# A change to a kernel

A Trainium2 kernel in Tile. Each change is traced through the code before it is run; then its result is given, and at the end why.

## The inputs

From the reference program:

~~~python
kernel_name = 'mk_decoder_preln_d4_seqx_r8_7e2dc1'
~~~

The reference program's inputs, by name, type and shape:

~~~text
x: float32 [4, 256, 128]
ctx_1024: float32 [4, 256, 128]
itok_BxS_0_511: int32 [4, 256]
L0_attn_W_Q: float32 [8, 128, 16]
L0_attn_W_K: float32 [8, 128, 16]
L0_attn_W_V: float32 [8, 128, 16]
L0_attn_W_G: float32 [128, 128]
L0_attn_W_O: float32 [128, 128]
L0_attn_gn_weight: float32 [128]
L0_attn_gn_bias: float32 [128]
L0_xattn_w_q: float32 [128, 128]
L0_xattn_w_kv: float32 [128, 16]
L0_xattn_w_concat: float32 [128, 128]
L0_ffn_router_w: float32 [16, 128]
L0_ffn_gate_up_proj: float32 [16, 128, 256]
L0_ffn_down_proj: float32 [16, 128, 128]
L0_ffn_shared_gate_w: float32 [512, 128]
L0_ffn_shared_up_w: float32 [512, 128]
L0_ffn_shared_down_w: float32 [128, 512]
L1_attn_q: float32 [128]
L1_attn_k: float32 [128]
L1_attn_log_decay: float32 [16]
L1_attn_norm_weight: float32 [128]
L1_attn_o_w: float32 [128, 128]
L1_xattn_w_kv_comp: float32 [128, 32]
L1_xattn_w_q_down: float32 [128, 48]
L1_xattn_w_q_up: float32 [48, 1024]
L1_xattn_w_q_rope: float32 [48, 1024]
L1_xattn_w_k_up: float32 [32, 1024]
L1_xattn_w_k_rope: float32 [32, 64]
L1_xattn_w_v_up: float32 [32, 1024]
L1_xattn_w_out: float32 [1024, 128]
L1_ffn_router_indices: int32 [256, 2]
L1_ffn_routing_weights: float32 [256, 8]
L1_ffn_gate_up_proj: float32 [8, 128, 256]
L1_ffn_gate_up_proj_bias: float32 [8, 256]
L1_ffn_down_proj: float32 [8, 128, 128]
L1_ffn_down_proj_bias: float32 [8, 128]
L2_attn_Wq: float32 [128, 128]
L2_attn_bq: float32 [128]
L2_attn_Wk: float32 [128, 128]
L2_attn_bk: float32 [128]
L2_attn_Wv: float32 [128, 128]
L2_attn_bv: float32 [128]
L2_attn_Wo: float32 [128, 128]
L2_attn_bo: float32 [128]
L2_xattn_Wq: float32 [128, 128]
L2_xattn_bq: float32 [128]
L2_xattn_Wk: float32 [128, 128]
L2_xattn_bk: float32 [128]
L2_xattn_Wv: float32 [128, 128]
L2_xattn_bv: float32 [128]
L2_xattn_Wo: float32 [128, 128]
L2_xattn_bo: float32 [128]
L2_ffn_ln1_w: float32 [128]
L2_ffn_ln1_b: float32 [128]
L2_ffn_w1: float32 [512, 128]
L2_ffn_b1: float32 [512]
L2_ffn_ln2_w: float32 [512]
L2_ffn_ln2_b: float32 [512]
L2_ffn_w2: float32 [128, 512]
L2_ffn_b2: float32 [128]
L3_attn_Wq: float32 [128, 1024]
L3_attn_bq: float32 [1024]
L3_attn_Wk: float32 [128, 1024]
L3_attn_bk: float32 [1024]
L3_attn_Wv: float32 [128, 1024]
L3_attn_bv: float32 [1024]
L3_attn_Wo: float32 [1024, 128]
L3_attn_bo: float32 [128]
L3_xattn_Wq: float32 [128, 128]
L3_xattn_bq: float32 [128]
L3_xattn_Wk: float32 [128, 128]
L3_xattn_bk: float32 [128]
L3_xattn_Wv: float32 [128, 128]
L3_xattn_bv: float32 [128]
L3_xattn_ln_g: float32 [128]
L3_xattn_ln_b: float32 [128]
L3_xattn_Wo: float32 [128, 128]
L3_xattn_bo: float32 [128]
L3_ffn_shared_up: float32 [512, 128]
L3_ffn_shared_gate: float32 [512, 128]
L3_ffn_shared_down: float32 [128, 512]
L3_ffn_routed_up: float32 [7, 512, 128]
L3_ffn_routed_gate: float32 [7, 512, 128]
L3_ffn_routed_down: float32 [7, 128, 512]
L3_ffn_router_w: float32 [7, 128]
~~~

## The kernel

This version passes the check below. Parts that the changes do not touch are left out, as marked.

~~~python
import math
from contextlib import ExitStack
import numpy as np
import concourse.bass as bass
import concourse.tile as tile
from concourse import mybir
from concourse._compat import with_exitstack
from concourse.ap import dram_disjoint_views
from concourse.masks import make_causal_mask, make_identity
F32 = mybir.dt.float32
F32R = mybir.dt.float32r
BF16 = mybir.dt.bfloat16
# ... lines 13 to 17 left out
P = 128
# ... lines 19 to 22 left out
TILES0, TILES3 = 19, 14
class Slab:
    def __init__(self):
        self.cols, self.at, self.parts = 0, {}, []
# ... lines 27 to 29 left out
        self.at[name] = (self.cols, a.shape)
# ... lines 31 to 37 left out
    def view(self, t, name):
        c, shape = self.at[name]
# ... lines 40 to 59 left out
def rows(v):
    return np.broadcast_to(np.asarray(v).reshape(1, -1), (P, np.asarray(v).size))
# ... lines 62 to 83 left out
def turn_table():
    half = 32
    step = np.arange(-255, 258)[:, None] - np.arange(3)[None, :]
    ang = step[:, :, None] * (1.0 / 10000.0 ** (np.arange(half) / half))[None, None, :]
    cos, sin = np.cos(ang), np.sin(ang)
    t = np.stack([np.concatenate([cos, cos], axis=2), np.concatenate([-sin, sin], axis=2)], axis=1)
    return t.reshape(len(step), 384).astype(np.float32)
def windows(c):
    z = np.zeros((B, 2, D), np.float32)
    c = np.concatenate([z, np.asarray(c), z], axis=1)
    return np.concatenate([c[:, 2 - j : 260 - j] for j in range(3)], axis=2).reshape(B * (S + 2), 3 * D)
def alibi_slopes():
    start = 2.0 ** (-(2.0 ** (-(math.log2(16) - 3))))
    return np.array([start * start**i for i in range(16)], np.float64)
def pack(a):
# ... lines 99 to 105 left out
    v = np.zeros((P, 8, 32), np.float32)
# ... lines 107 to 127 left out
    q.add("lo", np.tile((np.arange(32) == 9) * 1.0, 4).reshape(P, 1))
# ... lines 129 to 132 left out
    slope = alibi_slopes().reshape(4, 4) * math.sqrt(8.0)
    for g in range(4):
        al[:, 2 * g : 2 * g + 2, g] = 1.0
        al[:, 8:10, g] = -slope[g][:, None, None] * np.arange(S)
# ... lines 137 to 139 left out
    m.add("iota", rows(np.arange(32)))
    m.add("full", rows(P * np.arange(4)))
    for n in (4, 8):
        m.add(f"first{n}", rows(np.arange(64) % n > 0))
# ... lines 144 to 147 left out
    m.add("bo3", rows(a["L3_attn_bo"]))
# ... lines 149 to 167 left out
    q.add("t", np.arange(P)[:, None] + P * (np.arange(8) % 2)[None, :] - 255)
    q = s["L1X"] = Slab()
    q.add("qd", a["L1_xattn_w_q_down"])
    g = np.zeros((96, 16, 48), np.float32)
# ... lines 172 to 192 left out
    for n in ("attn", "xattn"):
# ... lines 194 to 200 left out
        q.add("bv", rows(a[f"L2_{n}_bv"]))
        q.add("o", a[f"L2_{n}_Wo"])
        q.add("bo", rows(a[f"L2_{n}_bo"]))
    q = s["L2F"] = Slab()
    for n in ("b1", "ln2_w", "ln2_b"):
        q.add(n, rows(a["L2_ffn_" + n]))
    q = s["L2Fw"] = Slab()
    q.add("w1", a["L2_ffn_w1"].T)
    q.add("w2", by_group(np.ascontiguousarray(a["L2_ffn_w2"].T)).reshape(P, 512))
    for n in ("ln1_w", "ln1_b", "b2"):
        q.add(n, rows(a["L2_ffn_" + n]))
# ... lines 212 to 218 left out
    for x in "qkvo":
        q.add(x, a[f"L3_xattn_W{x}"].T)
        q.add("b" + x, rows(a[f"L3_xattn_b{x}"]))
# ... lines 222 to 233 left out
    plain = {
        "L0G": np.ascontiguousarray(rows_of(gu[:, :, :P], gu[:, :, P:], a["L0_ffn_down_proj"])),
        "L3G": np.ascontiguousarray(rows_of(g3, u3, d3)),
        "x": a["x"],
        "ctxT": np.ascontiguousarray(a["ctx_1024"].reshape(B * S, D).T),
# ... lines 239 to 244 stand in the diff
def name_of(t):
    return t.tensor.name.split("#")[0]
class Clock:
    WINDOW, FULL = 3.4, 2900
    def __init__(self):
        self.free = dict.fromkeys(("pe", "dve", "act", "pool", "sp", "dma"), 0.0)
        self.written, self.read, self.used, self.before, self.turns, self.full = {}, {}, {}, {}, {}, {}
# ... lines 252 to 254 left out
    def left(self, kind, i):
        name = self.last.get((kind, i))
        return math.inf if name in self.held or name in self.unread else self.used.get(name, 0.0)
# ... lines 258 to 272 left out
    def tile(self, t, pool, tag, bufs):
        turns = self.turns.setdefault((pool, tag), [])
        if len(turns) >= bufs:
            self.before[t.tensor.name] = turns[-bufs]
        turns.append(t.tensor.name)
# ... lines 278 to 286 left out
    def length(self, unit, op, out, ins, at, summed):
        n = max(int(np.prod(a.shape[1:])) for a in (out, *ins))
        if unit == "pe":
            n = int(np.prod(ins[1].shape[1:]))
            passes = 1 if ins[1].dtype != F32 else 2 if op == "transpose" else 4
            rows, cols = ins[0].shape[0], out.shape[0]
            w = int(at / self.WINDOW)
            self.full[w] = self.full.get(w, 0.0) + n * passes * rows * cols / P / P
            t = max(n, 64) * passes * 0.00042 * 1.1
            t *= {32: 0.6, 64: 0.64}.get(rows, 1.0) * {32: 0.38, 64: 0.8}.get(cols, 1.0)
# ... lines 297 to 309 left out
        if unit == "act":
            return 0.19 + (0.00081 if F32R != out.dtype else 0.0014) * n + 0.2 * summed
# ... lines 312 to 316 left out
    def add(self, unit, op, args, kw):
# ... lines 318 to 325 left out
        if "accum_out" in kw:
            outs.append(kw["accum_out"])
        ins = [a for a in aps if all(a is not o for o in outs)]
        assert not self.gone & {a.tensor.name for a in aps}, [a.tensor.name for a in aps]
        at = self.free[unit]
        for a in ins:
            at = max(at, self.ready(a) + 0.1)
        for o in outs:
            name = name_of(o)
            if name in self.before:
                at = max(at, self.used.get(self.before[name], 0.0) + 0.1)
                self.gone.add(self.before.pop(name))
            if unit != "pe":
                at = max(at, *(self.read.get(n, 0.0) for n in self.names(o)))
        if "dma_start" in op:
            at += 0.96 if unit == "pool" else 0.37 if unit == "act" else 0.07
            self.free[unit] = at
            t = min(int(np.prod(a.shape)) for a in (outs[0], ins[0])) * 4 / 190e3
            at = self.free["dma"] = max(at, self.free["dma"]) + t
            at += 2.0
        else:
            at += self.length(unit, op, outs[0], ins, at, len(outs) > 1)
            self.free[unit] = at
        for o in outs:
            for n in self.names(o):
                self.written[n] = self.used[n] = at
        for a in ins:
            self.unread.discard(name_of(a))
            for n in self.names(a):
                self.used[n], self.read[n] = max(at, self.used.get(n, 0.0)), max(at, self.read.get(n, 0.0))
class Timed:
# ... lines 357 to 365 left out
    def fill(self, out):
        bank = self.clock.lift(out)
        if bank is not None:
            one, many = self.filler
            for _ in range(10):
# ... lines 371 to 378 left out
class Threads:
    def __init__(self, clock):
        self.clock, self.live = clock, []
    def start(self, gen, side=None):
        self.live.append([self.clock.free["pe"], (), gen, side])
        if side is not None:
            side.live += 1
    def when(self, t):
        at = t[0]
        for need in t[1]:
            if isinstance(need, bass.AP):
                at = max(at, self.clock.ready(need))
            elif isinstance(need, Side):
                at = math.inf if need.live else at
            elif callable(need):
                at = max(at, need())
            else:
                at = max(at, t[0] + need)
# ... lines 397 to 417 left out
def tile_decoder(ctx: ExitStack, tc: tile.TileContext, slabs, dram, out):
# ... lines 419 to 423 left out
    const = ctx.enter_context(tc.tile_pool(name="const", bufs=1))
    wts = ctx.enter_context(tc.tile_pool(name="wts", bufs=SLOTS))
    work = ctx.enter_context(tc.tile_pool(name="work", bufs=1))
    small = ctx.enter_context(tc.tile_pool(name="small", bufs=2))
    far = ctx.enter_context(tc.tile_pool(name="far", bufs=1, space=bass.MemoryType.DRAM))
    psum = ctx.enter_context(tc.tile_pool(name="psum", bufs=2, space=bass.MemoryType.PSUM))
    def evac(o, i):
        if clock.free["dve"] < clock.free["act"]:
            nc.vector.tensor_copy(o, i)
        else:
            nc.scalar.copy(o, i)
# ... lines 435 to 438 left out
    class Weights:
        def __init__(self, name, tile, cuts=()):
            self.slab, self.t = slabs[name], tile
            n = self.slab.cols
            for c0, c1 in zip((0, *cuts), (*cuts, n)):
                nc.sync.dma_start(self.t[:, c0:c1], dram[name][:, c0:c1])
        def __getitem__(self, name):
            return self.slab.view(self.t, name)
# ... lines 447 to 449 left out
    class Ring:
        def __init__(self, hf, order, more):
            self.hf, self.order, self.got, self.n = hf, order, {}, 0
            self.free, self.ids, self.users = set(), {}, {}
            self.before = {}
            for names, count in (([n for n in order if n not in more], SLOTS), (list(more), 2)):
                for i, name in enumerate(names):
# ... lines 457 to 459 left out
        def pump(self):
            while self.n < len(self.order):
                name = self.order[self.n]
                gathered = name[:3] in ("L0G", "L3G")
                if self.before[name] not in (None, *self.free) or (gathered and name[:3] not in self.ids):
                    break
                if name in self.more:
                    if not late:
                        assert "keys" in shared
                        late.append(const.tile([P, 2, 1536], F32, tag="late", name="late"))
                    t = late[0][:, self.more.index(name) % 2, :]
                else:
                    dtype = F32R if name == "al" else F32
                    t = wts.tile([P, SLOT], dtype, tag=f"wts{self.hf}", name=f"w_{name}_{self.hf}")
                    clock.tile(t, "wts", self.hf, SLOTS)
                if gathered:
                    self.gather(name, t)
                else:
                    cuts = (slabs[name].at["V"][0],) if name == "L0A" else ()
                    t = t if name == "al" else Weights(name, t, cuts)
                self.got[name] = t
                self.n += 1
        def gather(self, name, t):
            ids, k = self.ids[name[:3]], int(name[3:])
            n = 4 if name[:3] == "L0G" else 1
            cols = 1536 // n
            for i in range(n * k, min(n * k + n, ids.shape[1])):
                row = nc.sync.value_load(ids[0:1, i : i + 1], min_val=0, max_val=dram[name[:3]].shape[0] - P)
                nc.sync.dma_start(t[:, cols * (i - n * k) :][:, :cols], dram[name[:3]][bass.ds(row, P), :])
# ... lines 489 to 491 left out
        def __getitem__(self, name):
            assert name in self.got, name
            return self.got[name]
        def there(self, *names):
            return lambda: 0.0 if all(name in self.got for name in names) else math.inf
# ... lines 497 to 504 left out
    for hf in range(2):
        for of, shape in ((ys, [P, 4, P]), (yTs, [P, 512])):
            n = "y" if of is ys else "yT"
            of.append(const.tile(shape, F32, tag=f"{n}{hf}", name=f"{n}{hf}"))
            clock.split.add(name_of(of[-1]))
        t = const.tile([P, 4, P], F32, tag=f"x{hf}", name=f"x{hf}")
        clock.split.add(name_of(t))
        nc.sync.dma_start(t, dram["x"][2 * hf : 2 * hf + 2].rearrange("b (c p) d -> p (b c) d", p=P))
        xs.append(t)
    segi = const.tile([P, 8], I32, tag="segi", name="segi")
    first_half = ["L0A", "L0TQ", "L0TK", "C8", "L0X"]
    first_half += ["L0F4"] + [f"L0G{i}" for i in range(5)]
# ... lines 517 to 519 left out
    routed3 = [f"L3G{i}" for i in range(TILES3)]
    shared = {}
    rings = [
        Ring(0, first_half + ["L3F7"] + routed3, []),
        Ring(1, ["L1K"] + [n for n in first_half if n not in alone] + routed3 + ["L3F7"], [n for i, n in enumerate(routed3) if i % 5 > 2]),
    ]
    nc.sync.dma_start(segi, dram["seg"])
    wM, wX = kept("M"), kept("L1X")
    ctxT = const.tile([P, B * S], F32, tag="ctxT", name="ctxT")
    nc.sync.dma_start(ctxT, dram["ctxT"])
# ... lines 530 to 546 left out
    nc.vector.tensor_tensor(earlier, upper, ident, ALU.subtract)
    mhalf = const.tile([P, 1], F32, tag="mhalf", name="mhalf")
    nc.gpsimd.memset(mhalf, -0.5)
    places = [far.tile([P * TILES0, P], F32, tag=f"places{hf}", name=f"places{hf}") for hf in range(2)]
    results = [far.tile([P * TILES0, P], F32, tag=f"results{hf}", name=f"results{hf}") for hf in range(2)]
    SHARED = {"sc": range(2), "ps": range(2), "av": range(2), "t4": range(6)}
    def free(kind):
        return lambda: clock.vacant(kind, SHARED[kind])
    sc_free, ps_free, t4_free = free("sc"), free("ps"), free("t4")
    def hold(t):
        clock.held.add(t.tensor.name)
    def release(t):
        clock.held.remove(t.tensor.name)
    def within(key):
        return lambda: 0.0 if key in shared else math.inf
    def part(hf, batches):
        ring, b = rings[hf], batches[0]
        n = 2 * len(batches)
        c0 = 2 * (b % 2)
        x, y, yT = xs[hf][:, c0 : c0 + n, :], ys[hf][:, c0 : c0 + n, :], yTs[hf][:, c0 * P : (c0 + n) * P]
        side = Side(threads)
        who = f"{hf}" if len(batches) == 2 else f"b{b}"
        def slot(pool, kind, ids, name, shape, dtype):
            i = min(ids, key=lambda i: clock.left(kind, i))
            assert clock.left(kind, i) < math.inf, (kind, name)
            t = pool.tile(list(shape), dtype, tag=f"{kind}{i}", bufs=1, name=f"{name}_{who}")
            clock.take(t, kind, i)
            if kind == "sc" or (kind == "ps" and np.prod(shape[1:]) == 512 and dtype == F32):
                bank = t[:, 0, :] if kind == "sc" else t
                clock.banks[name_of(t)] = bank if len(bank.shape) == 2 else bank.rearrange("p a b -> p (a b)")
# ... lines 577 to 584 stand in the diff
            return slot(work, "gt", batches, name, shape, dtype)
        def sm(name, shape, dtype=F32, bufs=2, own=False):
            tag = f"{name if own else 'sm'}{'x'.join(map(str, shape[1:]))}{dtype}_{who}"
            t = small.tile(list(shape), dtype, tag=tag, bufs=bufs, name=f"{name}_{who}")
            clock.tile(t, "small", tag, bufs)
            return t
        def ps(name, shape=(P, 512), dtype=F32):
            return slot(psum, "ps", SHARED["ps"], name, shape, dtype)
        def sc_tile(name):
            return slot(psum, "sc", SHARED["sc"], name, (P, 2, 512), F32)
        def av_tile(name, shape=(P, 512)):
            return slot(psum, "av", SHARED["av"], name, shape, F32)
        def av_free():
            return clock.vacant("av", SHARED["av"])
        def t2_free():
            return clock.vacant("t2", [2 * i + j for i in batches for j in range(2)])
        def rsqrt(var, eps, scale=1.0):
            n = int(np.prod(var.shape[1:]))
            o = sm("ri", list(var.shape), bufs=1 if n == 16 else 3, own=True)
# ... lines 604 to 606 left out
        def layernorm(src, dst, n):
# ... lines 608 to 615 left out
            for t in range(n):
                nc.vector.tensor_scalar(
                    dst[:, t, :], src[:, t, :], mv[:, t, 0:1], rs[:, t : t + 1], ALU.subtract, ALU.mult
                )
        def transposed(src, n, name):
            pt = ps(name, (P, n * P))
            for t in range(n):
                pe.transpose(pt[:, t * P : (t + 1) * P], src[:, t, :], ident)
            return pt
        def normalised():
            yield from layernorm(x, y, n)
            yield y, ps_free
            pt = transposed(y, n, "yt")
            evac(yT, pt)
# ... lines 630 to 642 left out
        def retention():
# ... lines 644 to 650 left out
            for n in "QK":
                r = qk[n] = big("qt" if n == "Q" else "kt", f"r{n}", [P, 2, S])
                for g in range(2):
                    yield ps_free
                    pq = ps(f"p{n}_{g}", (P, 2, S))
                    pe.matmul(pq[:, 0, :], w[n][:, g, :], yT, start=True, stop=True)
                    pe.matmul(pq[:, 1, :], w[n + "s"][:, g, :], yT, start=True, stop=True)
                    m = t2(f"m{n}_{g}", (P, 2, S))
# ... lines 659 to 664 left out
            v = big("v", "rv", [P, 2, S])
            evac(v, pv)
# ... lines 667 to 672 left out
            hold(gate)
            ring.done("L0A", "L0TQ", "L0TK", users=2)
            q, k = qk["Q"], qk["K"]
            def scores(hp):
# ... lines 677 to 686 left out
                s = t4(f"rp{hp}", [P, 2, 3 * P])
                nc.scalar.copy(s[:, :, P : 2 * P], sc[:, :, P : 2 * P])
# ... lines 689 to 695 left out
                hold(s)
                return s
            yf = big("ot", "yf", [P, 2, S])
            av = []
            def product(hp, s):
                g, r0 = hp // 2, hp % 2 * 2
                if hp % 2 == 0:
                    av.append(av_tile(f"ry{hp}", (P, S)))
# ... lines 704 to 713 left out
                release(s)
                if hp % 2:
                    evac(yf[:, g, :], av[-1])
            yield q, k
            waiting = []
            for hp in range(4):
                yield sc_free, t4_free
                waiting.append((hp, scores(hp)))
# ... lines 722 to 754 left out
            pt = transposed(yn, 2, "ynT")
# ... lines 756 to 804 left out
        def attention8(stage, c8, pre, values, wo, causal=False):
# ... lines 806 to 850 left out
            pt = ps(f"{stage}nt", (P, S))
# ... lines 852 to 855 left out
            ot = big("ot", f"{stage}o", [P, 4, S])
# ... lines 857 to 902 left out
            def product(g, ps2):
# ... lines 904 to 914 left out
                for p in ps2:
                    release(p)
                evac(ot[:, g, :], av)
            yield nmT
            waiting, u = [], 0
            while u < 8 or waiting:
                go = max(sc_free(), t4_free()) if u < 8 and len(waiting) < 4 else math.inf
                if len(waiting) > 1 and (len(waiting) > 2 or u == 8 or go == math.inf):
# ... lines 923 to 925 left out
                else:
                    yield sc_free, t4_free
                    waiting.append(second(u))
                    u += 1
            release(v(0, 0))
            yield ot, ps_free
            on = t2(f"{stage}on", (P, 2, P))
            for c in range(2):
                yield ps_free
                pt = ps(f"{stage}ot{c}", (P, 4, P))
                for g in range(4):
                    pe.transpose(pt[:, g, :], ot[:, g, c * P : (c + 1) * P], ident)
                h = pt.rearrange("p g (r j) -> p (g r) j", j=32)
# ... lines 939 to 947 left out
            pt = transposed(on, 2, f"{stage}oT")
            o = t2(f"{stage}of", (P, S))
            evac(o, pt)
# ... lines 951 to 955 left out
        def cross0():
# ... lines 957 to 959 left out
            def pre():
# ... lines 961 to 963 left out
                kt = big("kt", "xk", [P, S], F32R)
                halves(kt, pk, c8["lk"], None, None)
                qt = big("qt", "xq", [P, 4, S], F32R)
# ... lines 967 to 980 left out
        def heads16(stage, slab, causal, cross):
# ... lines 982 to 988 left out
            def pre():
                qt = big("qt", f"{stage}q", [P, 4, S], F32R)
                kt = big("kt", f"{stage}k", [P, 4, S], F32R)
# ... lines 992 to 1016 left out
        def gate_up(n, parts):
            gu = sc_tile("gu")
            m = parts[0][2].shape[1]
            for k in range(2):
                for i, part in enumerate(parts):
                    pe.matmul(gu[:, k, m * i : m * i + m], part[k], part[2], start=True, stop=True)
            m *= len(parts)
            h = big(("qt", "kt")[n % 2], "h", [P, 512])
            hold(h)
            nc.scalar.copy(h[:, :m], gu[:, 0, :m])
# ... lines 1027 to 1029 left out
            hold(gu)
            def rest():
                yield h
                nc.vector.tensor_tensor(h[:, :m], h[:, :m], gu[:, 1, :m], ALU.mult)
                release(gu)
                yield sl
                nc.vector.scalar_tensor_tensor(h[:, :m], sl[:, :m], 1.0, h[:, :m], ALU.add, ALU.mult)
                done.append(h)
            side.start(rest())
            return h, lambda: clock.ready(h) if done else math.inf
        def h_free(n):
            return lambda: clock.vacant(("qt", "kt")[n % 2], batches)
        def shared_expert(name):
# ... lines 1043 to 1046 left out
            def product(i):
                pe.matmul(acc, w["d"][:, i, :], hs[i][0], start=(i == 0), stop=(i == 3))
                release(hs[i][0])
            for i in range(4):
                yield sc_free, t2_free, h_free(i)
                hs.append(gate_up(i, [(w["g"][:, i, :], w["u"][:, i, :], yT)]))
                if i > 1:
                    yield hs[i - 2][1]
                    product(i - 2)
            for i in (2, 3):
                yield hs[i][1]
# ... lines 1058 to 1064 stand in the diff
                mine,
                wM["iota"][:, :experts].unsqueeze(2).to_broadcast([P, experts, n]),
                idx.unsqueeze(1).to_broadcast([P, experts, n]),
                ALU.is_equal,
            )
            yield mine
# ... lines 1071 to 1080 left out
            filled = room[:, 64 : 64 + 4 * experts].rearrange("p (e n) -> p e n", n=4)
            nc.vector.tensor_tensor(
                filled,
                upto[:, :, n - 1].unsqueeze(2).to_broadcast([P, experts, 4]),
                wM["full"].unsqueeze(1).to_broadcast([P, experts, 4]),
                ALU.is_gt,
            )
            count = sm("count", [P, experts])
            nc.vector.tensor_reduce(count, filled, AX.X, ALU.add)
            end = sm("end", [P, experts])
            nc.vector.tensor_tensor_scan(end, ones[:, :experts], count, 0.0, ALU.mult, ALU.add)
            nc.vector.tensor_tensor(count, end, count, ALU.subtract)
            at = upto.rearrange("p e n -> p (e n)")
            nc.vector.tensor_tensor(at, at, pk[:, 1, :], ALU.subtract)
            nc.vector.tensor_tensor(at, at, pk[:, 0, :], ALU.add)
            nc.vector.scalar_tensor_tensor(
# ... lines 1097 to 1107 stand in the diff
                    in_=y[:, k % 4, :],
                    in_offset=None,
                )
            past = room[:, 128 : 128 + tiles * experts].rearrange("p (t e) -> p t e", e=experts)
            nc.vector.tensor_tensor(
                past,
                end.unsqueeze(1).to_broadcast([P, tiles, experts]),
                wM["iota"][:, :tiles].unsqueeze(2).to_broadcast([P, tiles, experts]),
                ALU.is_le,
            )
            ids = sm("ids", [P, TILES0], bufs=1)[:, :tiles]
            nc.vector.tensor_reduce(ids, past, AX.X, ALU.add)
            nc.vector.tensor_scalar(ids, ids, used - 1.0, float(P), ALU.min, ALU.mult)
# ... lines 1121 to 1143 stand in the diff
                w = ring[f"{name}{s}"]
                release(h)
                if per == 4:
                    o = av_tile("eo", (P, 4, P))
                    for i in range(m):
                        pe.matmul(
# ... lines 1150 to 1152 left out
                else:
                    if s % 2 == 0:
                        outs.append(av_tile("eo", (P, 4, P)))
# ... lines 1156 to 1165 left out
                ring.done(f"{name}{s}")
            def bank(s):
                return 0.0 if per == 1 and s % 2 else av_free
            def store(j, m, o):
                e = t2("eos", (P, 4, P))
                nc.scalar.mul(e[:, :m, :], o[:, :m, :], 0.5)
# ... lines 1172 to 1181 stand in the diff
                w = ring[f"{name}{s}"]
                m = min(per, tiles - per * s)
                c = per * s % 4
                x4 = xT[per * s // 4]
                if per == 4:
                    parts = [
# ... lines 1188 to 1190 left out
                else:
                    parts = [
                        (w[:, P * i : P * i + P], w[:, 512 + P * i : 512 + P * i + P], x4[:, c * P : c * P + P])
                        for i in range(4)
                    ]
                yield sc_free, t2_free, h_free(s), x4, w
# ... lines 1197 to 1204 stand in the diff
                    product(*down.pop(0)[:3])
            release(x4)
            while down:
                yield down[0][3], bank(down[0][0]), t2_free
                product(*down.pop(0)[:3])
        def collected(placei):
            n = placei.shape[1]
            t = big("v", "got", [P, n, P])
            for k in range(n):
                nc.gpsimd.indirect_dma_start(
                    out=t[:, k, :],
                    out_offset=None,
                    in_=results[hf],
                    in_offset=bass.IndirectOffsetOnAxis(ap=placei[:, k : k + 1], axis=0),
                )
            return t
        def add_half(acc):
# ... lines 1222 to 1225 left out
            pt = transposed(o.rearrange("p (t q) -> p t q", q=P), 4, "fT")
            nc.vector.tensor_tensor(x, pt.rearrange("p (t q) -> p t q", q=P), x, ALU.add)
        def experts0():
            nc.sync.dma_start(
                places[hf].rearrange("(a p) d -> p a d", p=P), ones.unsqueeze(1).to_broadcast([P, TILES0, P])
            )
            got = []
            side.start(routes0(got))
            yield from shared_expert("L0F4")
            yield side
            yield from routed("L0G", TILES0, 4, 1)
            yield results[hf]
            t = collected(got[0])
            yield t
            nc.vector.tensor_tensor(x, x, t, ALU.add)
        def routes0(got):
# ... lines 1242 to 1245 left out
            lg = sm("lg", [P, 4, 16], bufs=1)
            nc.vector.tensor_copy(lg, pl)
            mx = sm("mx", [P, 4, 8])
            ix = sm("ix", [P, 4, 8], U32, bufs=1)
            for t in range(4):
                nc.vector.max(mx[:, t, :], lg[:, t, :])
                nc.vector.max_index(ix[:, t, :], mx[:, t, :], lg[:, t, :])
            ixf = sm("ixf", [P, 4])
            nc.vector.tensor_copy(ixf, ix[:, :, 0])
            sg = sm("sg", [P, 4])
            nc.scalar.activation(sg, mx[:, :, 0], AF.Tanh, scale=0.5)
# ... lines 1257 to 1263 stand in the diff
            e = sm("le", [P, 1])
            nc.vector.tensor_scalar(e, w["ld"], -1.0, 80.0, ALU.mult, ALU.min)
            nc.scalar.activation(e, e, AF.Exp)
            nc.vector.tensor_scalar(e, e, 1.0, None, ALU.add)
            nc.vector.reciprocal(e, e)
# ... lines 1269 to 1299 left out
        def latent_keys():
# ... lines 1301 to 1318 left out
            at = sm("lat", [P, 2, 8])
            for b in range(B):
                nc.vector.tensor_scalar(at[:, 0, 2 * b : 2 * b + 2], s[:, 2 * b : 2 * b + 2], 258.0 * b, None, ALU.add)
            nc.vector.tensor_tensor(at[:, 1], s, w["t"], ALU.subtract)
            ati = const.tile([P, 2, 8], I32, tag="lati", name="lati")
            nc.vector.tensor_copy(ati, at)
            uT = const.tile([P, 24, P], F32, tag="late", name="luT")
            kv = const.tile([P, 8, 3, 32], F32, tag="lkv", name="lkv")
            def fetch(i):
                got = []
                for n, k, tag in (("ctx3", 0, "ot"), ("turn", 1, "v")):
                    t = big(tag, f"lg{n}{i}", [P, 384])
                    nc.gpsimd.indirect_dma_start(
                        out=t,
                        out_offset=None,
                        in_=dram[n],
                        in_offset=bass.IndirectOffsetOnAxis(ap=ati[:, k, i : i + 1], axis=0),
                    )
                    got.append(t)
                return got
            got = [fetch(0), fetch(1)]
            wk = gt("lwk", [P, 160])
            hold(wk)
# ... lines 1342 to 1354 left out
            hold(mkv)
            evac(mkv, pm)
            for i in range(8):
                rows3, turns = got.pop(0)
                yield rows3, turns, ps_free
                pt = transposed(rows3.rearrange("p (j f) -> p j f", j=3), 3, f"lrT{i}")
                rT = t2(f"lrTs{i}", (P, 3, P))
                evac(rT.rearrange("p j t -> p (j t)"), pt)
# ... lines 1363 to 1372 left out
                nc.scalar.copy(u[:, :, 64:96], pk[:, :, 0:32])
# ... lines 1374 to 1378 left out
                if i + 2 < 8:
                    got.append(fetch(i + 2))
# ... lines 1381 to 1384 left out
                nc.scalar.copy(uT[:96, 3 * i : 3 * i + 3, :].rearrange("p j t -> p (j t)"), pu[:96])
            release(wk)
            release(mkv)
            shared["keys"] = mask, uT, kv
            ring.done("L1K")
        def latent_prepare(w, wa, wb):
# ... lines 1391 to 1398 left out
            for i in range(2):
                evac(g[64:96, :, i, :], pg[64:96, i, 0:384].rearrange("p (a c) -> p a c", c=48))
            wo = const.tile([P, 4, P], F32, tag="mwo", name="mwo")
            for g in range(4):
                for pr in range(2):
                    po = ps(f"mo{g}_{pr}", (P, P))
# ... lines 1405 to 1410 left out
                    for j in (pr, pr + 2):
                        evac(wo[32 * j : 32 * j + 32, g, :], po[32 * j : 32 * j + 32, :])
# ... lines 1413 to 1415 left out
        def latent():
# ... lines 1417 to 1467 left out
            def values(t):
# ... lines 1469 to 1481 left out
                pt = transposed(zs[1][:, t].rearrange("p (g h) c -> p g (h c)", g=4), 4, f"lzT{i}")
# ... lines 1483 to 1494 left out
        def experts1():
# ... lines 1496 to 1510 left out
            pt = ps("c8T", (P, S))
# ... lines 1512 to 1558 left out
            for e in range(8):
                yield sc_free, h_free(e)
                waiting.append((e, *inner(e)))
# ... lines 1562 to 1602 left out
        def ternary():
# ... lines 1604 to 1619 left out
            pt = ps("bq", (P, n * P), BF16)
# ... lines 1621 to 1659 left out
        def heads64():
# ... lines 1661 to 1664 left out
            at = {}
# ... lines 1666 to 1677 left out
            def project_v(i):
                v, ot = at["v"], at["ot"] = big("v", f"hv{i}", [P, 2, 512]), big("ot", f"ho{i}", [P, 4, S])
# ... lines 1680 to 1686 left out
            def project_out(i):
                ot = at["ot"]
# ... lines 1689 to 1701 left out
            def scores(hp):
# ... lines 1703 to 1714 left out
                nm = sm("nm", (P, 2, 2), bufs=4, own=True)
                nc.vector.tensor_reduce(nm, sc.rearrange("p i (d c) -> p i d c", c=S), AX.X, ALU.max, negate=True)
                p = t4(f"h6p{hp}", [P, 2, 2, S])
                hold(p)
                ssum = sm("ssum", (P, 2, 2), bufs=4, own=True)
# ... lines 1720 to 1729 left out
                def rest():
                    yield ssum
                    rec = sm("rec", (P, 2, 2), bufs=4, own=True)
# ... lines 1733 to 1738 left out
                    done.append(p)
                side.start(rest())
                return p, lambda: clock.ready(p) if done else math.inf
            def product(hp, p, when):
                if hp % 4 == 0:
                    yield from project_v(hp // 4)
                v, ot = at["v"], at["ot"]
                pts = []
                for i in range(2):
                    yield when, ps_free, t2_free
                    pt = ps(f"h6pt{hp}_{i}")
                    for kc in range(2):
                        for qc in range(2):
                            pe.transpose(
                                pt[:, kc * S + qc * P : kc * S + qc * P + P], p[:, i, qc, kc * P : (kc + 1) * P], ident
                            )
                    t = t2(f"h6pT{hp}_{i}")
                    evac(t, pt)
                    pts.append(t)
                release(p)
# ... lines 1759 to 1770 left out
                nc.vector.tensor_scalar(ot[:, hp % 4, :], av, wM["b3v"][:, hp : hp + 1], None, ALU.add)
# ... lines 1772 to 1774 left out
            for hp in range(8):
                if hp % 4 == 0:
                    yield from project_qk(hp // 4)
                yield sc_free, t4_free, *at["qk"]
                waiting.append((hp, *scores(hp)))
# ... lines 1780 to 1783 left out
        def across_heads():
# ... lines 1785 to 1788 left out
            both = big("v", "as", [P, 3, n, P])
            hold(both)
            for i, m in enumerate("kqv"):
# ... lines 1792 to 1797 left out
            en = big("ot", "en", [P, n * 16, 16])
            hold(en)
# ... lines 1800 to 1805 left out
            for t in range(n):
                k, q = (both[:, i, t, :].rearrange("p (h d) -> p h d", d=8) for i in range(2))
                for i in range(2):
                    m = big(("qt", "kt")[i], f"am{t}{i}", [P, 8, 16, 8])
# ... lines 1810 to 1815 left out
                    waiting.append((en[:, 16 * t + 8 * i : 16 * t + 8 * i + 8, :], m))
# ... lines 1817 to 1821 left out
            nc.vector.tensor_tensor(en, en, mx.unsqueeze(2).to_broadcast([P, 16 * n, 16]), ALU.subtract)
# ... lines 1823 to 1831 left out
            for t in range(n):
                v = both[:, 2, t, :].rearrange("p (g d) -> p d g", d=8)
                for i in range(2):
                    m = big(("qt", "kt")[i], f"aw{t}{i}", [P, 8, 8, 16])
# ... lines 1836 to 1841 left out
                    waiting.append((o[:, t, 64 * i : 64 * i + 64].rearrange("p (h d) -> p h d", d=8), m))
# ... lines 1843 to 1845 left out
            release(both)
            release(en)
# ... lines 1848 to 1850 left out
            pt = transposed(z, n, "azT")
            zT = t2("azs", (P, n * P))
            nc.vector.tensor_scalar(zT, pt, w["lg"], w["lb"], ALU.mult, ALU.add)
            yield zT, ps_free
            po = ps("apo", (P, n, P))
            for t in range(n):
                pe.matmul(po[:, t, :], zT[:, t * P : (t + 1) * P], w["o"], start=True, stop=True)
            add(po)
            ring.done("L3X", users=2)
        def experts3():
            got = []
# ... lines 1862 to 1877 stand in the diff
        def routes3(got):
            yield ps_free
            pl = ps("lg3", (P, 4, 7))
            for t in range(4):
                pe.matmul(pl[:, t, :], yT[:, t * P : (t + 1) * P], wM["r3"], start=True, stop=True)
            nm = sm("nm3", [P, 4])
# ... lines 1884 to 1887 left out
            nc.vector.tensor_tensor(p7, pl, nm.unsqueeze(2).to_broadcast([P, 4, 7]), ALU.subtract)
# ... lines 1889 to 1892 left out
            nc.vector.reciprocal(r7, s7)
            nc.vector.tensor_tensor(p7, p7, r7.unsqueeze(2).to_broadcast([P, 4, 7]), ALU.mult)
            mx = sm("mx3", [P, 4, 8])
            ix = sm("ix3", [P, 4, 8], U32, bufs=1)
            for t in range(4):
                nc.vector.max(mx[:, t, :], pr[:, t, :])
# ... lines 1899 to 1905 stand in the diff
            rd = sm("rd3", [P, 4])
            nc.vector.reciprocal(rd, den)
            tv = sm("tv3", [P, 4, 2])
            nc.vector.tensor_tensor(tv, mx[:, :, 0:2], rd.unsqueeze(2).to_broadcast([P, 4, 2]), ALU.mult)
            got.extend((tv, placei))
        def head():
# ... lines 1912 to 1930 left out
    def half(hf):
        batches = (2 * hf, 2 * hf + 1)
        latent_keys, experts0, experts3 = part(hf, batches)
        parts = [part(hf, (b,)) for b in batches]
        side = Side(threads)
        if hf == 1:
            yield from latent_keys()
        for head, _ in parts:
            side.start(head())
        yield side
        yield from experts0()
        for _, tail in parts:
            side.start(tail())
        yield side
        yield from experts3()
    for hf in range(2):
        threads.start(half(hf))
    threads.run()
def kernel(**inputs):
# ... lines 1950 to 1954 left out
    arrays, dram = {}, {}
    for name, a in [*plain.items(), *((n, s.array()) for n, s in slabs.items())]:
        a = np.ascontiguousarray(a)
        arrays[f"in_{name}_dram"] = a
        dram[name] = nc.dram_tensor(f"in_{name}_dram", a.shape, mybir.dt.from_np(a.dtype), kind="ExternalInput").ap()
    out = nc.dram_tensor("out_0_dram", (B, S, D), F32, kind="ExternalOutput").ap()
    with _tile.TileContext(nc) as tc:
        tile_decoder(tc, slabs, dram, out)
    r = _run(nc, [arrays], core_ids=[0])
    return r.results[0]["out_0_dram"]
~~~

## The check

Each version is built for the chip and then run in the instruction-level simulator with its race detector on. The run must end, and the outputs must be finite and agree with the reference within bounds. A version can fail by a data race, a semaphore race, a deadlock, NaN or inf, wrong values, a read of memory that it has not written, or a refusal by the build. The simulator fills memory that was never written with NaN and refuses most reads of bytes that still belong to an earlier tile. Tile gives a tile its slot at its first write; tiles of one tag take their slots in the order in which the code first writes them, while other ready work may be reordered; a deadlock over slots is found when the kernel is built.

## Change 1, to the kernel above

~~~diff
--- before.py
+++ after.py
@@ -239,6 +239,7 @@
         "ctx3": windows(a["ctx_1024"]),
         "turn": turn_table(),
         "seg": np.ascontiguousarray(a["itok_BxS_0_511"].reshape(2 * B, P).T),
+        "io": rows(np.arange(512)),
         "ridx": np.ascontiguousarray(a["L1_ffn_router_indices"].reshape(2, P, 2).transpose(1, 0, 2)),
     }
     return s, plain
@@ -577,8 +578,8 @@
             return t
         def t2(name, shape=(P, 512), dtype=F32):
             return slot(work, "t2", [2 * i + j for i in batches for j in range(2)], name, shape, dtype)
-        def t4(name, shape):
-            return slot(work, "t4", SHARED["t4"], name, shape, F32)
+        def t4(name, shape, dtype=F32):
+            return slot(work, "t4", SHARED["t4"], name, shape, dtype)
         def big(tag, name, shape, dtype=F32):
             return slot(work, tag, batches, name, shape, dtype)
         def gt(name, shape, dtype=F32):
@@ -1058,7 +1059,7 @@
                 product(i)
             ring.done(name)
             yield from add_half(acc)
-        def dispatch(name, idx, experts, used, tiles):
+        def dispatch(name, idx, experts, used, tiles, here=False):
             n = idx.shape[1]
             mine = sm("mine", [P, 64], BF16, bufs=1).rearrange("p (e n) -> p e n", n=n)
             nc.vector.tensor_tensor(
@@ -1097,11 +1098,11 @@
                 upto, count.unsqueeze(2).to_broadcast([P, experts, n]), float(P), upto, ALU.mult, ALU.add
             )
             nc.vector.tensor_tensor(upto, upto, mine, ALU.mult)
-            place = sm("place", [P, n])
+            place = sm("place", [P, n], bufs=1, own=True)
             nc.vector.tensor_reduce(place, upto.rearrange("p e n -> p n e"), AX.X, ALU.add)
             placei = sm("placei", [P, n], I32)
             nc.vector.tensor_copy(placei, place)
-            for k, view in enumerate(dram_disjoint_views(places[hf], n)):
+            for k, view in enumerate(() if here else dram_disjoint_views(places[hf], n)):
                 nc.gpsimd.indirect_dma_start(
                     out=view,
                     out_offset=bass.IndirectOffsetOnAxis(ap=placei[:, k : k + 1], axis=0),
@@ -1121,23 +1122,48 @@
             idsi = sm("idsi", [P, TILES0], I32, bufs=1)[:, :tiles]
             nc.vector.tensor_copy(idsi, ids)
             ring.numbers(name, idsi)
-            return placei
-        def routed(name, tiles, per, behind):
+            return placei, place
+        def routed(name, tiles, per, behind, here=None):
             loaded, xT, down, outs = {}, {}, [], []
+            def picked(k):
+                rows2, io, place = here
+                m = min(4, tiles - 4 * k) * P
+                at = place
+                if k > 0:
+                    at = sm("at", [P, 8], bufs=2, own=True)
+                    nc.vector.tensor_scalar(at, place, -512.0 * k, None, ALU.add)
+                ones2 = []
+                for j in range(2):
+                    yield t4_free
+                    o = t4(f"oh{k}_{j}", [P, 2, 512], F32R)
+                    for i in range(2):
+                        t = 2 * j + i
+                        nc.vector.tensor_scalar(o[:, i, :m], io[:, :m], at[:, t : t + 1], None, ALU.is_equal)
+                        nc.vector.scalar_tensor_tensor(
+                            o[:, i, :m], io[:, :m], at[:, 4 + t : 5 + t], o[:, i, :m].bitcast(F32), ALU.is_equal, ALU.add
+                        )
+                    ones2.append(o)
+                yield ones2[0], ones2[1], ps_free
+                pt = ps(f"xsT{k}")
+                for i in range(8):
+                    t = i // 2
+                    pe.matmul(pt[:, :m], rows2[:, i % 2, t, :], ones2[t // 2][:, t % 2, :m], start=(i == 0), stop=(i == 7))
+                turned(k, pt, m)
             def load(i):
                 t = loaded[i] = big("v", f"xs{i}", [P, 8, P])
                 m = min(8, tiles - 8 * i)
                 nc.sync.dma_start(
                     t[:, :m, :], places[hf][1024 * i : 1024 * i + P * m].rearrange("(a p) d -> p a d", p=P)
                 )
-            def turn4(k):
-                m = min(4, tiles - 4 * k)
-                pt = transposed(loaded[k // 2][:, k % 2 * 4 : k % 2 * 4 + m, :], m, f"xsT{k}")
-                xT[k] = big("ot", "xT", [P, 512])
+            def turned(k, pt, m):
+                xT[k] = big("v" if here else "ot", "xT", [P, 512])
                 hold(xT[k])
                 if k > 0:
                     release(xT[k - 1])
-                evac(xT[k][:, : m * P], pt)
+                evac(xT[k][:, :m], pt)
+            def turn4(k):
+                m = min(4, tiles - 4 * k)
+                turned(k, transposed(loaded[k // 2][:, k % 2 * 4 : k % 2 * 4 + m, :], m, f"xsT{k}"), m * P)
                 if k == 1 and tiles > 16:
                     load(2)
             def product(s, h, m):
@@ -1172,10 +1198,13 @@
                 nc.scalar.dma_start(
                     results[hf][P * j : P * (j + m)].rearrange("(a p) d -> p a d", p=P), e[:, :m, :]
                 )
-            for i in range(2):
-                load(i)
-            yield loaded[0], ps_free
-            turn4(0)
+            if here:
+                yield from picked(0)
+            else:
+                for i in range(2):
+                    load(i)
+                yield loaded[0], ps_free
+                turn4(0)
             steps = -(-tiles // per)
             for s in range(steps):
                 yield ring.there(f"{name}{s}")
@@ -1197,8 +1226,11 @@
                 h, when = gate_up(s, parts)
                 k = (per * s + 4) // 4
                 if k not in xT and 4 * k < tiles and per * (s + 1) % 4 == 0:
-                    yield loaded[k // 2], ps_free
-                    turn4(k)
+                    if here:
+                        yield from picked(k)
+                    else:
+                        yield loaded[k // 2], ps_free
+                        turn4(k)
                 down.append((s, h, m, when))
                 if len(down) > behind:
                     yield down[0][3], bank(down[0][0]), t2_free
@@ -1257,7 +1289,7 @@
             nc.vector.tensor_scalar(sg, sg, 0.5, 0.5, ALU.mult, ALU.add)
             for t in range(4):
                 nc.vector.tensor_scalar(y[:, t, :], y[:, t, :], sg[:, t : t + 1], None, ALU.mult)
-            got.append((yield from dispatch("L0G", ixf, 16, 16, TILES0)))
+            got.append((yield from dispatch("L0G", ixf, 16, 16, TILES0))[0])
         def linear_prepare(w):
             lam = const.tile([P, S], F32, tag="lam", name="lam")
             cols = const.tile([P, 2], F32, tag="lcols", name="lcols")
@@ -1862,16 +1894,29 @@
             side.start(routes3(got))
             if hf == 0:
                 yield from shared_expert("L3F7")
-            yield side
-            yield from routed("L3G", TILES3, 1, 1 + hf)
+                yield side
+                yield from routed("L3G", TILES3, 1, 1)
+            else:
+                ys2 = big("v", "yh", [P, 2, 4, P], F32R)
+                hold(ys2)
+                io = big("ot", "io", [P, 512])
+                hold(io)
+                nc.sync.dma_start(io, dram["io"])
+                nc.scalar.copy(ys2[:, 0], y)
+                nc.vector.tensor_tensor(ys2[:, 1], y, ys2[:, 0].bitcast(F32), ALU.subtract)
+                yield lambda: 0.0 if got else math.inf
+                yield from routed("L3G", TILES3, 1, 2, (ys2, io, got[0]))
+                release(ys2)
+                release(io)
+                yield side
             if hf == 1:
                 side.start(shared_expert("L3F7"))
             yield results[hf]
-            t = collected(got[1])
+            t = collected(got[2])
             yield t
             for k in range(8):
                 nc.vector.scalar_tensor_tensor(
-                    x[:, k % 4, :], t[:, k, :], got[0][:, k % 4, k // 4 : k // 4 + 1], x[:, k % 4, :], ALU.mult, ALU.add
+                    x[:, k % 4, :], t[:, k, :], got[1][:, k % 4, k // 4 : k // 4 + 1], x[:, k % 4, :], ALU.mult, ALU.add
                 )
             yield side
             nc.sync.dma_start(out[2 * hf : 2 * hf + 2].rearrange("b (c p) d -> p (b c) d", p=P), x)
@@ -1899,7 +1944,8 @@
                 nc.vector.max_index(ix[:, t, :], mx[:, t, :], pr[:, t, :])
             ixf = sm("ixf3", [P, 2, 4])
             nc.vector.tensor_copy(ixf.rearrange("p j t -> p t j"), ix[:, :, 0:2])
-            placei = yield from dispatch("L3G", ixf.rearrange("p j t -> p (j t)"), 8, 7, TILES3)
+            placei, place = yield from dispatch("L3G", ixf.rearrange("p j t -> p (j t)"), 8, 7, TILES3, hf == 1)
+            got.append(place)
             den = sm("den3", [P, 4])
             nc.vector.tensor_tensor(den, mx[:, :, 0], mx[:, :, 1], ALU.add)
             nc.vector.tensor_scalar(den, den, 1e-9, None, ALU.add)
~~~

### Trace

1. The diff, hunk by hunk.
 - `pack`: adds a plain DRAM input `"io": rows(np.arange(512))`, shape 128 x 512.
 - `t4`: gains a `dtype` argument; tags t40 to t45.
 - `dispatch`: gains `here`; `place` moves to its own tag with `bufs=1`; the scatter into `places[hf]` is skipped if `here`; it returns `placei, place`.
 - `routed`: gains `here` and the generator `picked(k)`, which builds one-hot tiles in t4 and runs eight matmuls into a `ps` bank. `turned` now allocates `xT[k]` from tag "v" if `here`, else from "ot".
 - `routed`, start and loop: `picked(0)` and `picked(k)` replace `load` and `turn4` if `here`.
 - `routes0`: takes element `[0]` of the returned pair.
 - `experts3`: for hf 1, allocates `ys2` ("v", held) and `io` ("ot", held), loads `io` by `nc.sync.dma_start`, splits y into two F32R parts, waits for `got`, then calls `routed`. Indices of `got` move by one.
 - `routes3`: unpacks the pair and appends `place` to `got`.

2. `t4` with a dtype. The default stays F32, so older callers are unchanged. The F32R tile [P, 2, 512] has 4096 bytes per partition. The F32 tile `[P, 2, 2, S]` of `heads64`, in the same tags, also has 4096 bytes for S = 256. There is no growth.

3. `got` indices. `routes3` appends `place` and then runs `got.extend((tv, placei))`, giving [place, tv, placei]. The readers use `collected(got[2])` and `got[1][:, k % 4, ...]`, which match for both halves. For hf 0, `yield side` comes before these reads. For hf 1, `yield lambda: 0.0 if got else math.inf` precedes `got[0]`, and `yield side` follows `routed`. In `experts0`, `collected(got[0])` receives `placei` through `[0]`. This closes.

4. `place` as a rotating tile. The tag is built from name, shape and `who`. In the four-tile part of hf 1 there is one [P, 4] allocation from `routes0` and one [P, 8] from `routes3`. The tags differ by shape, so nothing printed overwrites the [P, 8] tile while `picked` reads it. Closed.

5. Values of `picked`. `idx` is laid out "p (j t)", so column t is the first choice and column 4 + t the second. `at[:, t]` and `at[:, 4 + t]` match that. For k = 0, `io` runs over 0..511 against `place`. For k = 1, `place - 512`. For k = 3, m = min(4, 14 - 12) * 128 = 256 columns. A token sent to two experts has two distinct places, so the sum of the two comparisons is 0 or 1. The matmul gives out[d, slot] = sum over p of rows2[p, d] * onehot[p, slot], the transposed gather. Loop i = 0..7 covers t = 0..3 with the high and low part, start at i = 0 and stop at i = 7, in one bank of 512 fp32. Empty slots become 0. The arithmetic holds.

6. Removed scatter and loads. With `here` true, `places[1]` is not written by this stage and `load` is never called for it. `turn4`, which calls `load(2)`, is not reached either. No read of the skipped data remains.

7. Slots of tag "v" for hf 1. `big` is `slot(work, tag, batches, name, shape, dtype)`, and this part has batches (2, 3), so "v" has two slots, v2 and v3. `ys2 = big("v", "yh", ...)` takes one, and `hold(ys2)` keeps it until after `routed`. `picked(0)` calls `turned(0, ...)`: `xT[0] = big("v", ...)` takes the other, and `hold(xT[0])` keeps it. Both are now held.

8. Does anything release one before `xT[1]`? Trips s = 0, 1, 2 give (s + 1) % 4 of 1, 2, 3, so no new block. At s = 3, k = (3 + 4) // 4 = 1, k is not in `xT`, 4 < 14 and (3 + 1) % 4 == 0, so `yield from picked(1)` runs. The lines in `turned` are, in order, `xT[k] = big("v" if here else "ot", "xT", [P, 512])`, `hold(xT[k])`, then `if k > 0: release(xT[k - 1])`. The release comes after the allocation. `release(x4)` stands after the loop, and `release(ys2)` after `routed`.

9. What does the allocation do? `slot` computes `i = min(ids, key=lambda i: clock.left(kind, i))` and then `assert clock.left(kind, i) < math.inf, (kind, name)`. `left` returns `math.inf` if the slot's last name is in `self.held`. Both v2 and v3 hold held names: `yh` and `xT[0]`. The assertion fails for ("v", "xT"). Could the two names coincide so that a release frees both? A shared name for successive `xT` tiles would make the last `release(x4)` remove a missing key in the hf 0 path, so names are unique. Before the change the same order worked, because "ot" had two slots and only `xT` tiles were held there. The lines that fill `last` are left out, but `left` reads them under (kind, i), and `clock.take(t, kind, i)` gets exactly those arguments. The suspicion stands: the program cannot be traced past s = 3 of hf 1.

10. The `io` input. `rows` returns `np.broadcast_to(np.asarray(v).reshape(1, -1), ...)` without a cast, and `np.arange(512)` is int64 on a usual host. It goes into `plain`, not into a Slab. `kernel` does `a = np.ascontiguousarray(a)` and `mybir.dt.from_np(a.dtype)`, again without a cast. `turn_table` ends in `.astype(np.float32)` and `windows` starts from float32 zeros; `io` has neither.

11. What follows from that? Either `from_np` has no int64, or the DRAM tensor has an 8-byte integer dtype and `nc.sync.dma_start(io, dram["io"])` moves it into an F32 tile. The Trainium skill's DMA page says that a cast during DMA is tied to the software path on GpSimd, enforced at build time; a transfer from the sync queue is the hardware path. So this operand is a refusal by itself. How `from_np` treats int64 is not shown, but neither branch yields a legal load.

12. Remaining places. `nc.scalar.copy(ys2[:, 0], y)` and the subtraction write F32R tiles in SBUF and are legal as printed. After `o_0` is read by its own `scalar_tensor_tensor` it is no longer in `unread`, so the next `t4` could in principle choose its slot. `min` picks the least recently used of six, which makes that unlikely though not excluded, and it matters only after the faults above.

13. Weighing. Two faults are independent of schedule, and both stop the kernel before any simulation: the int64 `io` input loaded by the sync queue into F32, met at the declaration or at the first `dma_start`, and the failed slot assertion at `xT[1]`, where both "v" slots are held. The second is a builder assertion in Python, not a cycle of waits, so it is not a deadlock found by the scheduler. The forecast is a refusal by the build.

Verdict before the run: the build refuses it (chance of passing: 3 in 100).

### Result

The version was refused by the build.

~~~text
ValueError: only gpsimd can initiate dmas that cast (dtypes that differ, or float32r to float32r), but attempted to cast in_=AP(tensor=DRamTensorHandle(name='in_io_dram', shape=VecI64([128, 512]), dtype=dt.int64, base_partition=0, manual_sbuf_range=None, manual_base_name=None, donated_from=None), offset=0, ap=[[512, 128], [1, 512]], const_val=None, runtime_checks=(), dep_tracking_offset=None) to out=AP(tensor=Tile(name='io_1_9524', shape=VecI64([128, 512]), dtype=dt.float32, base_partition=0, manual_sbuf_range=None, manual_base_name=None, donated_from=None), offset=0, ap=[[512, 128], [1, 512]], const_val=None, runtime_checks=(), dep_tracking_offset=None)
  line 404, in run: need = next(t[2])
  line 1991, in half: yield from experts3()
  line 1904, in experts3: nc.sync.dma_start(io, dram["io"])
  line 365, in call: return getattr(self.engine, op)(*args, **kw)
~~~

## Trying a fix

Steps 10 and 11 found it: the message's int64 `in_io_dram`, [128, 512], meets float32 `io_1_9524` at line 1904. A float32 `arange` removes the cast. Step 9's held "v" slots need alternating tags, and `picked(3)` must pass 256 PSUM columns, not 512, to `evac`.

~~~diff
--- before.py
+++ after.py
@@ -240,5 +240,5 @@
         "turn": turn_table(),
         "seg": np.ascontiguousarray(a["itok_BxS_0_511"].reshape(2 * B, P).T),
-        "io": rows(np.arange(512)),
+        "io": rows(np.arange(512, dtype=np.float32)),
         "ridx": np.ascontiguousarray(a["L1_ffn_router_indices"].reshape(2, P, 2).transpose(1, 0, 2)),
     }
@@ -1149,5 +1149,5 @@
                     t = i // 2
                     pe.matmul(pt[:, :m], rows2[:, i % 2, t, :], ones2[t // 2][:, t % 2, :m], start=(i == 0), stop=(i == 7))
-                turned(k, pt, m)
+                turned(k, pt[:, :m], m)
             def load(i):
                 t = loaded[i] = big("v", f"xs{i}", [P, 8, P])
@@ -1157,5 +1157,5 @@
                 )
             def turned(k, pt, m):
-                xT[k] = big("v" if here else "ot", "xT", [P, 512])
+                xT[k] = big("v" if here and k % 2 == 0 else "ot", "xT", [P, 512])
                 hold(xT[k])
                 if k > 0:
~~~

The load now has one dtype. Beside the held `ys2` and `io`, `xT[0]` and `xT[2]` use the other "v" slot, `xT[1]` and `xT[3]` the other "ot" slot, each released before its slot is asked for again. The slice makes both sides of the last `evac` 256 wide. Left over: the unheld one-hot tiles in "t4", the few extra bytes of `small`, and float32r rules in left-out wrappers. A pass is more likely than not. Chance of passing: 73 in 100.

The patched version passed the check.

The run confirms that the three edits together pass, with the load's dtypes equal; the patched version was not run on a chip. The patch cures the fault and gives up nothing of the change. The slot and slice edits had no run of their own, and the slot fault rests partly on left-out lines of `Clock`. The one-hot tiles in "t4" stay unheld until their matmuls.

## Why change 1 failed

A DMA issued from the sync queue may not change the dtype. The refusal states this, and the Trainium skill's DMA page agrees: a cast during DMA belongs to the software path on GpSimd, while SP issues hardware-path DMAs. Before the change no `io` input existed; the printed builder of `turn` ends in a cast to float32.

On a chip. The build refuses this version, so no program exists and nothing reaches a chip.

The trace in hindsight. The forecast was right, and steps 10 and 11 decided it. The run settles the doubt about int64: the DRAM tensor is declared, and the DMA is refused. Step 13's "Two faults are independent of schedule" falls short: the code shows a third. Step 5 worked out m = 256 for k = 3 but did not carry it into `evac`, whose source keeps 512 columns. The patched version mends that and the slot fault of steps 7 to 9, but no run reached either one, and the test that a copy of unequal widths would meet is not printed.

To carry over. When a change adds a host array as a kernel input, follow its numpy dtype to the DRAM declaration and compare it with the destination tile; only a DMA issued from GpSimd may cast.
